# A change to a kernel

A Trainium2 kernel in raw Bass for eight cores. Each change is traced through the code before it is run; then its result is given, and at the end why.

## The inputs

The reference program's inputs, by name, type and shape, before any split over the cores:

~~~text
L0_attn_x: float32 [2, 4096, 2048]
L0_attn_w_dq: float32 [2048, 128]
L0_attn_gamma_q: float32 [128]
L0_attn_w_uq: float32 [128, 2048]
L0_attn_w_dkv: float32 [2048, 192]
L0_attn_gamma_kv: float32 [128]
L0_attn_w_ukv: float32 [128, 1280]
L0_attn_w_o: float32 [4096, 2048]
L0_ffn_w_up: float32 [4096, 2048]
L0_ffn_w_down: float32 [2048, 4096]
~~~

## The kernel

This version passes the check below. Parts that the changes do not touch are left out, as marked.

~~~python
import contextlib
import numpy as np
import ml_dtypes
import concourse.bass as bass
import concourse.mybir as mybir
from concourse.bass_utils import run_bass_kernel_spmd
F32 = mybir.dt.float32
BF16 = mybir.dt.bfloat16
I32 = mybir.dt.int32
AF = mybir.ActivationFunctionType
ALU = mybir.AluOpType
AX = mybir.AxisListType
BFD = ml_dtypes.bfloat16
B, S, D = 2, 4096, 2048
H, NKV = 16, 4
CQ, QN, QR = 128, 96, 32
CKV, KR = 128, 64
KN, VD = 64, 256
THETA = 1e4
EPS = 1e-5
CSC = float(1.0 / np.sqrt(128.0))
P = 128
NCH = 8
OWN = 8
IFF = 2 * D
NPC = 64
class Counts:
# ... lines 28 to 31 left out
    def up(self, sem, *name, by=1):
        self.n[sem] = self.n.get(sem, 0) + by
        if name:
            self.at[(sem,) + name] = self.n[sem]
    def __call__(self, sem, *name):
        if self.known is None:
            return 1
        return self.known[(sem,) + name]
    def now(self, sem):
        return self.n.get(sem, 0)
def ap3(tensor, off, dims, row=0):
    return bass.AP(tensor, off + row * dims[0][0], dims)
class Pair:
    def __init__(self, n, tiles, diag, first, last):
        self.n, self.tiles, self.diag, self.first, self.last = n, tiles, diag, first, last
        self.width = max(o + w for _, _, o, w in tiles)
# ... lines 48 to 59 left out
PAIRS = attention_pairs()
# ... lines 61 to 73 left out
SLOT, LAND, PRIOR = {}, {}, {}
# ... lines 75 to 82 left out
def build_program():
    first = Counts()
# ... lines 85 to 87 left out
def _write(c):
# ... lines 89 to 97 left out
    wuq_p = din("wuq_p", (CQ, 2048))
    wuk = din("wuk", (CKV, NKV * KN))
    wuv_t = din("wuv_t", (P, 8 * CKV))
    wo_pc = din("wo_pc", (32, P, D))
    w_pc = din("w_pc", (NPC, P, D))
    gq_col = din("gq_col", (CQ, 1))
    gkv_col = din("gkv_col", (CKV, 1))
    gkv_bc = din("gkv_bc", (P, CKV))
    ropeK = din("ropeK", (NCH, P, 512))
    ropeQ = din("ropeQ", (P, OWN * 64))
    mask32 = din("mask32", (P, 32), BF16)
    iden_b = din("iden_b", (P, P), BF16)
    sel_b = din("sel_b", (P, 132), BF16)
    ones_b = din("ones_b", (P, P), BF16)
    ones_f = din("ones_f", (P, P))
# ... lines 113 to 117 left out
    def sem(name):
        return top.enter_context(nc.semaphore(name))
    with top:
# ... lines 121 to 127 left out
        R_W = region(65536)
        R_Q = region(32768)
        R_Y = region(32768)
        R_R = region(24576)
        R_K = region(32768)
        R_I = region(16384)
        R_S = region(4096)
        Q4 = [at(f"q4_{i}", D, BF16, R_Q + 4096 * i) for i in range(OWN)]
# ... lines 136 to 141 left out
        wuvb = at("wuvb", 8 * CKV, BF16, R_Y + 24576 + 6144)
        o_ = R_W
# ... lines 144 to 146 left out
        wuqb = at("wuqb", D, BF16, o_ + 34816)
        qtok = at("qtok", D, BF16, o_ + 38912)
        rkt = [at(f"rkt{i}", 512, F32, o_ + 43008 + 2048 * i) for i in range(2)]
        rqt = at("rqt", OWN * 64, F32, o_ + 47104)
# ... lines 151 to 156 left out
        cqb = at("cqb", P, BF16, o_ + 56832)
        cqT = at("cqT", P, BF16, o_ + 57088)
        wukb = at("wukb", 256, BF16, o_ + 57344)
        wukf = at("wukf", 256, F32, o_ + 57856)
        gbc = at("gbc", CKV, F32, o_ + 58880)
        gqc = at("gqc", 1, F32, o_ + 59392)
        gkc = at("gkc", 1, F32, o_ + 59424)
        gw0 = at("gw0", 8, F32, o_ + 59456)
        selb = at("selb", 132, BF16, o_ + 59520)
        xo = [at(f"xo{i}", 512, BF16, o_ + 59808 + 1024 * i) for i in range(4)]
        ksq = at("ksq", D, BF16, R_I)
        qsq = at("qsq", D, BF16, R_I + 4096)
        wuqf = at("wuqf", D, F32, R_I + 8192)
        wuvf = at("wuvf", 8 * CKV, F32, R_S)
# ... lines 171 to 186 left out
        iden = small("iden", P, BF16)
        onesb = small("onesb", P, BF16)
        onesf = small("onesf", P)
        maskb = small("maskb", 32, BF16)
# ... lines 191 to 194 left out
        km = small("km", 8)
        qm = small("qm", 8)
        kmx = small("kmx", 1)
        rt = small("rt", 8)
        ex = small("ex", 32)
        negB = small("negB", 32)
        rec = small("rec", 8)
        supv, rsupv, sdnv, rsdnv = small("supv", 1), small("rsupv", 1), small("sdnv", 1), small("rsdnv", 1)
        srow1, srow2 = small("srow1", OWN), small("srow2", OWN)
        hm = small("hm", OWN * 8)
        sc = small("sc", 48)
        mv = small("mv", OWN * 2)
        mv1 = small("mv1", OWN * 2)
        bst = small("bst", OWN * 24)
        bst1 = bst
        assert end[0] <= nc.sbuf_usable_end, end[0] - nc.sbuf_usable_end
        ps = top.enter_context(nc.psum_tensor("ps", [P, 4096], F32))
        psb = ps.bitcast(BF16)
        def bank(b):
            return ps[:, b * 512:(b + 1) * 512]
        def bankb(b):
# ... lines 216 to 221 stand in the diff
        spilled = [sem(f"x1_spilled{t}") for t in range(4)]
        res_landed = [sem(f"res_landed{t}") for t in range(4)]
        out_stored = sem("out_stored")
        pe1, dve1, act1, pool1 = sem("pe_kv"), sem("dve_kv"), sem("act_kv"), sem("pool_kv")
# ... lines 226 to 232 stand in the diff
                    yield from ((2 * p_, 0), (2 * p_ + 1, 0), (2 * p_, 1), (2 * p_ + 1, 1))
            else:
                for half in range(2):
                    for q in range(OWN):
                        yield q, half
        T_AFTER_UP = {4: 0, 6: 1}
        T_AFTER_DOWN = {(0, 0): 2, (0, 1): 3, (2, 0): 4, (2, 1): 5, (4, 0): 6, (4, 1): 7}
        def consumed(e, item):
            kind, k = item
            if kind == "x":
                e.wait_ge(pool1, c("pool1", "x", k))
            elif kind == "wo":
                e.wait_ge(pool2, c("pool2", "wo", k))
            elif kind == "ws" and k < 48:
                e.wait_ge(dve2, c("dve2", "ws", k))
            elif kind == "ws":
# ... lines 249 to 251 left out
        def landed(e, item):
            e.wait_ge(ring_landed[SLOT[item]], LAND[item])
        with nc.Block() as blk:
            @blk.sync
            def _(s):
                sources = {"x": x_pc, "wo": wo_pc, "ws": w_pc, "wf": w_pc}
                def piece(item):
                    if PRIOR[item]:
                        consumed(s, PRIOR[item])
                    s.dma_start(out=ring[SLOT[item]][:], in_=sources[item[0]][item[1]]
                                ).then_inc(ring_landed[SLOT[item]], 16)
# ... lines 263 to 268 stand in the diff
                residual(0)
                residual(1)
                for k in (48, 49):
                    piece(("ws", k))
                s.wait_ge(pe2, c("pe2", "pv", len(PAIRS) - 1))
# ... lines 274 to 302 left out
                s.wait_ge(out_stored, 16 * OWN)
            @blk.gpsimd
            def _(p):
                p.dma_start(out=wdkvb[:], in_=wdkv_t).then_inc(wts, 16)
                p.dma_start(out=wdqb[:], in_=wdq_t).then_inc(wts, 16)
                for n in range(32):
                    landed(p, ("x", n))
                    if n >= 4:
                        p.wait_ge(pe1, c("pe1", "x", n - 4))
                    src = ring[SLOT[("x", n)]]
                    p.tensor_copy(ap3(xo[n % 4], 0, [[512, P], [P, 4], [32, 4], [1, 32]]),
                                  ap3(src, 0, [[D, P], [512, 4], [P, 4], [1, 32]])).then_inc(pool1, 1)
                    c.up("pool1")
                    p.tensor_copy(xT[n % 6][:], src[:]).then_inc(pool1, 1)
                    c.up("pool1", "x", n)
                p.wait_ge(pe1, c("pe1", "T", NCH - 1))
                p.memset(ap3(zt, 0, [[S, P], [P, 32]]), 1.0).then_inc(pool1, 1)
                c.up("pool1", "z")
                for n in range(32):
# ... lines 322 to 324 left out
                    elif n == 0:
                        p.wait_ge(pe1, c("pe1", "qn", NCH - 1))
# ... lines 327 to 339 left out
                for t in range(OWN):
# ... lines 341 to 345 left out
                    for n in {5: (0, 1), 6: (2,), 7: (3,)}.get(t, ()):
# ... lines 347 to 357 left out
                for q in range(OWN):
                    hround(q)
                    for n in {0: (35,), 4: (36, 37, 38, 39)}.get(q, ()):
                        clip(n)
                for n in range(40, NPC):
                    clip(n)
            @blk.tensor
            def _(e):
                def main(r, k):
                    at0 = (r % 2) * 1024
# ... lines 368 to 374 stand in the diff
                        dc = 4 * k + q_
                        for j in range(4):
                            if j == 2:
                                e.matmul(ps[:, at0 + 384:at0 + 512],
                                         xo[n % 4][:, q_ * P:(q_ + 1) * P],
                                         wdqb[:, dc * P:(dc + 1) * P], start=False, stop=dc == 15)
                            o_ = at0 + (j // 2) * 512 + (j % 2) * 192
                            i = e.matmul(ps[:, o_:o_ + 192], xT[n % 6][:, q_ * 512 + j * P:q_ * 512 + (j + 1) * P],
                                         wdkvb[:, dc * 192:(dc + 1) * 192], start=dc == 0 and j % 2 == 0,
                                         stop=dc == 15 and j == 3)
                    i.then_inc(pe1, 1)
                    c.up("pe1", "x", n)
                def turn(r):
# ... lines 388 to 462 stand in the diff
                            rhs = ap3(Q4[i_], g * 512 + 32 * j, [[D, P], [P, 4], [1, P - 32 * j]])
                        else:
                            rhs = Q4[i_][:, g * 512:(g + 1) * 512]
                        i = e.matmul(ps[:, at0 + o_:at0 + o_ + w], Kf[:, ko:ko + P], rhs, start=True, stop=True)
                    i.then_inc(pe2, 1)
                    c.up("pe2", "s", k)
                def values(k):
                    p_ = PAIRS[k]
                    e.wait_ge(act2, c("act2", "exp", k))
                    if p_.diag:
# ... lines 473 to 478 stand in the diff
                        i = e.matmul(dst, zt[:, kt * P:(kt + 1) * P], E[k % 3][:, o_:o_ + w],
                                     start=p_.first and a == 0, stop=p_.last and a == 1)
                    i.then_inc(pe2, 1)
                    c.up("pe2", "pv", k)
                def unit(u):
                    h, k = u // 4, u % 4
                    if k == 0:
# ... lines 486 to 491 stand in the diff
                    i.then_inc(pe2, 1)
                    c.up("pe2", "wunit", u)
                def sums(n):
# ... lines 495 to 500 stand in the diff
                    i.then_inc(pe2, 1)
                    c.up("pe2", "l", n)
                def spread(n):
                    e.wait_ge(dve2, c("dve2", "dg", n))
                    e.matmul(bank(7), onesb[:], dg[n % 2][:], start=True, stop=True).then_inc(pe2, 1)
                    c.up("pe2", "bc", n)
# ... lines 507 to 521 stand in the diff
                        spread(spread_at[k])
                    if k in sums_at:
                        sums(sums_at[k])
                    if k < NP_:
                        values(k)
                def out(t, k):
                    if t:
                        e.wait_ge(dve3, c("dve3", "y", t - 1, k))
                    elif k == 0:
# ... lines 531 to 533 left out
                    for h in range(H):
                        i = e.matmul(bank(k), Q4[t][:, h * P:(h + 1) * P], Wp[h][:, k * 512:(k + 1) * 512],
# ... lines 536 to 551 left out
                for t in range(OWN):
                    for k in range(4):
                        out(t, k)
                        if t == 0 and k == 0:
                            e.wait_ge(dve3, c("dve3", "wtu"))
                            e.matmul(bank(7)[:, 0:2], onesf[:], wt[:, 0:2], start=True, stop=True).then_inc(pe3, 1)
# ... lines 558 to 592 left out
                def up(ic, q):
                    if ic:
                        e.wait_ge(act4_, c("act", "relu", ic - 1, q))
                    else:
                        e.wait_ge(dve3, c("dve3", "xT", q))
                        e.wait_ge(act3, c("act3", "xT", q))
                        if q < 4:
                            e.wait_ge(dve3, c("dve3", "y", 7, q))
                        elif q == 6:
                            e.wait_ge(dve3, c("dve3", "xT", 7))
                        elif q == 7:
                            e.wait_ge(dve4_, c("dve", "sd"))
                    matmuls(q, lambda k: xqT[q][:, k * P:(k + 1) * P], ic, True, True, q == 7, "up", ic, q)
                xturn(6)
                for q in range(OWN):
                    if q == 4:
                        xturn(7)
                    if q == 6:
                        e.wait_ge(dve3, c("dve3", "wtd"))
                        e.wait_ge(act3, c("act3", "xT", 7))
                        e.matmul(bank(7)[:, 0:2], onesf[:], wt[:, 2:4], start=True, stop=True).then_inc(pe4_, 1)
                        c.up("pe", "sd")
                    up(0, q)
                for ic in range(1, 8):
                    for q in range(OWN):
# ... lines 618 to 620 left out
                for oc in range(4):
                    for q, half in order(oc):
                        if half == 0 and oc:
                            e.wait_ge(dve4_, c("dve", "y", oc - 1, q))
                        elif half == 0:
# ... lines 626 to 632 left out
            def _(v):
                def done1(ins, *name):
                    ins.then_inc(dve1, 1)
                    c.up("dve1", *name)
                def own1():
# ... lines 638 to 651 stand in the diff
                    v.wait_ge(pe1, c("pe1", "x", 4 * r + 3))
                    for k, o_ in enumerate(spots):
                        done1(v.bn_stats(bsA[:, 6 * k:6 * k + 6], ps[:, o_:o_ + P]))
                    own1()
                    if r:
                        v.wait_ge(act1, c("act1", "rstd", r - 1))
                    for k in range(5):
                        done1(v.bn_aggr(mvA[:, 2 * k:2 * k + 2], bsA[:, 6 * k:6 * k + 6]))
                    own1()
                    var = ap3(mvA, 1, [[20, P], [2, 5]])
                    done1(v.tensor_scalar(var, var, float(EPS), None, op0=ALU.add), "var", r)
                    rk = rkt[r % 2]
                    v.wait_ge(rk_landed[r % 2], 16 * (r // 2 + 1))
                    done1(v.tensor_tensor(ap3(kt1, 0, [[256, P], [128, 2], [64, 2], [1, 64]]),
                                          ap3(ps, at0 + P, [[4096, P], [512, 2], [192, 2], [1, 64]]),
                                          ap3(rk, 0, [[512, P], [128, 2], [64, 2], [1, 64]]), op=ALU.mult))
                    for odd in range(2):
                        done1(v.tensor_tensor(ap3(kt2, odd, [[256, P], [128, 2], [64, 2], [2, 32]]),
                                              ap3(ps, at0 + P + 1 - odd, [[4096, P], [512, 2], [192, 2], [2, 32]]),
                                              ap3(rk, 256 + odd, [[512, P], [128, 2], [64, 2], [2, 32]]), op=ALU.mult))
                    own1()
                    if r:
                        v.wait_ge(pe1, c("pe1", "T", r - 1))
                    done1(v.tensor_tensor(krb[:], kt1[:], kt2[:], op=ALU.add), "krope", r)
                    v.wait_ge(act1, c("act1", "rstd", r))
                    for k, o_ in enumerate(spots):
                        dst = zt[:, (4 * r + k) * P:(4 * r + k + 1) * P] if k < 4 else cqb[:]
                        done1(v.tensor_scalar(dst, ps[:, o_:o_ + P], mvA[:, 2 * k:2 * k + 1], mvA[:, 2 * k + 1:2 * k + 2],
                                              op0=ALU.subtract, op1=ALU.mult), *(("z", r) if k == 4 else ()))
                def turned(r):
                    v.wait_ge(pe1, c("pe1", "T", r))
                    if r:
                        v.wait_ge(pe1, c("pe1", "kn", r - 1))
# ... lines 685 to 691 stand in the diff
                    v.wait_ge(pe1, c("pe1", "uq", r))
                    C_ = ap3(rqt, r * 64, [[OWN * 64, P], [0, H], [1, 32]])
                    done1(v.tensor_tensor(ap3(qt1, 0, [[512, P], [32, H], [1, 32]]),
                                          ap3(ps, 7 * 512, [[4096, P], [32, H], [1, 32]]), C_, op=ALU.mult))
                    for odd in range(2):
                        done1(v.tensor_tensor(ap3(qt2, odd, [[512, P], [32, H], [2, 16]]),
                                              ap3(ps, 7 * 512 + 1 - odd, [[4096, P], [32, H], [2, 16]]),
                                              ap3(rqt, r * 64 + 32 + odd, [[OWN * 64, P], [0, H], [2, 16]]), op=ALU.mult))
                    own1()
                    if r:
                        v.wait_ge(pe1, c("pe1", "qT", r - 1))
                    done1(v.tensor_tensor(ap3(qtok, 96, [[D, P], [P, H], [1, 32]]),
                                          ap3(qt1, 0, [[512, P], [32, H], [1, 32]]),
# ... lines 705 to 737 stand in the diff
                m3 = ap3(maskb, 0, [[32, P], [0, 4], [1, 32]])
                def mask(k):
                    v.wait_ge(act2, c("act2", "exp", k))
                    for a, (kt, j, o_, w) in enumerate(PAIRS[k].tiles):
                        e3 = ap3(E[k % 3], o_, [[1024, P], [w // 4, 4], [1, 32]])
                        done2(v.tensor_tensor(e3, e3, m3, op=ALU.mult), *(("mask", k) if a else ()))
                def unnormed(n):
# ... lines 745 to 748 left out
                    done2(v.tensor_copy(Ob[n % 2][:], bank(4 + n % 2)), "o", n)
                def weigh(n):
# ... lines 751 to 754 left out
                    done2(v.reciprocal(r_, bank(7)[:, 0:4]))
                    v.wait_ge(dve2, c.now("dve2"))
                    if n >= 2:
                        v.wait_ge(pe2, c("pe2", "bc", n - 2))
                    done2(v.tensor_tensor(ap3(dg[n % 2], 0, [[512, P], [P, 4], [1, P]]),
                                          ap3(iden, 0, [[P, P], [0, 4], [1, P]]),
                                          ap3(rec, n % 2 * 4, [[8, P], [1, 4], [0, P]]), op=ALU.mult), "dg", n)
                def normed(n):
                    v.wait_ge(pe2, c("pe2", "bc", n))
                    v.wait_ge(dve2, c("dve2", "o", n))
                    done2(v.tensor_tensor(Q4[n // 4][:, n % 4 * 512:(n % 4 + 1) * 512], Ob[n % 2][:], bank(7), op=ALU.mult),
                          "ot", n)
                def wunit(u):
                    v.wait_ge(pe2, c("pe2", "wunit", u))
                    done2(v.tensor_copy(Wp[u // 4][:, u % 4 * 512:(u % 4 + 1) * 512], bank(6)), "wp", u)
                def wsums(k):
                    item = ("ws", k)
                    landed(v, item)
                    done2(v.tensor_reduce(wsum[:, k:k + 1], ring[SLOT[item]][:], axis=AX.X, op=ALU.add,
                                          apply_absolute_value=True), "ws", k)
                o_at = {LAST_OF[n] + 1: n for n in range(32)}
                weigh_at = {LAST_OF[n] + 2: n for n in range(32)}
                ot_at = {LAST_OF[n] + 4: n for n in range(32)}
# ... lines 778 to 783 stand in the diff
                        normed(ot_at[k])
                    if k in weigh_at:
                        weigh(weigh_at[k])
                    if k - 1 in UNIT_AT:
# ... lines 788 to 793 left out
                def own3():
                    v.wait_ge(dve3, c.now("dve3"))
# ... lines 796 to 798 left out
                def scale(out, k, dn, own):
# ... lines 800 to 803 left out
                def wint(n):
                    landed(v, ("wf", n))
                    s_ = SLOT[("wf", n)]
                    done(v.tensor_scalar(ringi[s_][:], ring[s_][:], (rsupv if n < 32 else rsdnv)[:], None, op0=ALU.mult),
# ... lines 808 to 816 left out
                v.wait_ge(dve2, c.now("dve2"))
# ... lines 818 to 820 left out
                for t in range(OWN):
# ... lines 822 to 838 left out
                    v.wait_ge(act3, c("act3", "rstd", t))
# ... lines 840 to 857 left out
                wmean("sd", sdnv, rsdnv, done, lambda: v.wait_ge(dve4_, c.now("dve")), "sd")
                def own():
                    v.wait_ge(dve4_, c.now("dve"))
# ... lines 861 to 912 left out
                for oc in range(4):
                    for q in range(OWN):
                        if oc or q >= 2:
                            down(oc, q)
                        for n in wint_after.get((oc, q), ()):
                            wint(n)
                        if oc == 3:
# ... lines 920 to 924 left out
                            v.wait_ge(act4_, c("act", "rstd", q))
                            own()
                            done(v.tensor_scalar(y2[q][:], y2[q][:], mv[:, q * 2:q * 2 + 1], mv[:, q * 2 + 1:q * 2 + 2],
                                                 op0=ALU.subtract, op1=ALU.mult), "out", q)
            @blk.scalar
            def _(a):
# ... lines 931 to 945 stand in the diff
                    done1(a.activation(var, var, AF.Ln))
                    a.wait_ge(act1, c.now("act1"))
# ... lines 948 to 955 stand in the diff
                    done1(a.activation(qsq[:], Q4[r][:], AF.Square), "qsq", r)
                def keys(r):
                    a.wait_ge(pe1, c("pe1", "kn", r))
                    for odd in range(2):
# ... lines 960 to 966 stand in the diff
                    done1(a.activation(ksq[:], Kf[:, r * D:(r + 1) * D], AF.Square), "ksq", r)
                def queries(r):
                    a.wait_ge(pe1, c("pe1", "uq", r))
                    if r:
                        a.wait_ge(pe1, c("pe1", "qT", r - 1))
# ... lines 972 to 995 stand in the diff
                    at0 = (k % 2) * 1024
                    a.activation(E[k % 3][:, 0:p_.width], ps[:, at0:at0 + p_.width], AF.Exp, scale=CSC,
                                 bias=negB[:, p_.n:p_.n + 1]).then_inc(act2, 1)
                    c.up("act2", "exp", k)
# ... lines 1000 to 1002 left out
                def wsums(k):
                    item = ("ws", k)
                    landed(a, item)
                    done3(a.activation(ring[SLOT[item]][:], ring[SLOT[item]][:], AF.Abs, accum_out=wsum[:, k:k + 1]), "ws", k)
                def xcopy(t):
                    a.wait_ge(pe3, c("pe3", "xT", t, 1))
                    done3(a.activation(xqT[t][:, 1024:2048], bankb(7), AF.Copy), "xT", t)
# ... lines 1010 to 1012 left out
                for t in range(OWN):
# ... lines 1014 to 1017 left out
                    done3(a.activation(r_, r_, AF.Ln))
                    a.wait_ge(act3, c.now("act3"))
                    done3(a.activation(r_, r_, AF.Exp, scale=-0.5), "rstd", t)
                    for k in rest.get(t, ()):
# ... lines 1022 to 1030 left out
                def relu(ic, q):
                    k = ic * OWN + q
                    a.wait_ge(pe4_, c("pe", "up", ic, q))
                    if k >= 2:
                        a.wait_ge(dve4_, c("dve", "h", (k - 2) // OWN, (k - 2) % OWN))
# ... lines 1036 to 1049 left out
                for q in range(OWN):
# ... lines 1051 to 1053 left out
                    a.wait_ge(act4_, c.now("act"))
# ... lines 1055 to 1058 left out
def _host_inputs(inputs, core):
# ... lines 1060 to 1066 left out
    up = np.asarray(inputs["L0_ffn_w_up"], np.float32)
# ... lines 1068 to 1098 left out
    wuv = w_ukv[:, NKV * KN:].reshape(CKV, 8, P).transpose(2, 1, 0).reshape(P, 8 * CKV)
# ... lines 1100 to 1129 left out
~~~

## The check

Each version is built for the chip and then run in the instruction-level simulator with its race detector on. The run must end, and the outputs must be finite and agree with the reference within bounds. A version can fail by a data race, a semaphore race, a deadlock, NaN or inf, wrong values, a read of memory that it has not written, or a refusal by the build. The simulator fills memory that was never written with NaN and refuses most reads of bytes that still belong to an earlier tile.

## Change 1, to the kernel above

~~~diff
--- before.py
+++ after.py
@@ -216,6 +216,7 @@
             return psb[:, b * 1024:(b + 1) * 1024]
         consts = sem("consts_landed")
         wts = sem("weights_landed")
+        wuq_landed, wuv_landed = sem("wuq_landed"), sem("wuv_landed")
         rk_landed = [sem(f"rk_landed{i}") for i in range(2)]
         ring_landed = [sem(f"ring_landed{i}") for i in range(5)]
         xres_landed = [sem(f"xres_landed{t}") for t in range(OWN)]
@@ -226,7 +227,13 @@
         pe2, dve2, act2, pool2 = sem("pe_att"), sem("dve_att"), sem("act_att"), sem("pool_att")
         pe3, dve3, act3, pool3 = sem("pe_out"), sem("dve_out"), sem("act_out"), sem("pool_out")
         pe4_, dve4_, act4_, pool4_ = sem("ffn_pe"), sem("ffn_dve"), sem("ffn_act"), sem("ffn_pool")
-        NCONST, NWTS = 12 * 16, 2 * 16
+        NCONST, NWTS = 10 * 16, 2 * 16
+        FEW = 6
+        BOUNDS = ((0, FEW), (FEW, OWN))
+        BOUND_BANK = (1, 6)
+        NORM_BANK = {("k", r): 7 if r < 7 else 3 for r in range(NCH)}
+        NORM_BANK.update({("q", r): {5: 0, 6: 3, 7: 6}.get(r, 4) for r in range(NCH)})
+        assert all(PAIRS[k].width <= 512 for k in range(1, 11, 2)), "bank 3 is free up to pair 11"
         def order(oc):
             if oc in (0, 3):
                 for p_ in range(4):
@@ -263,6 +270,8 @@
                 def residual(t):
                     s.dma_start(out=y1[t][:], in_=x_own[t * P:(t + 1) * P, :]).then_inc(xres_landed[t], 16)
                 for item in STREAM[:N5]:
+                    if item == ("x", 2):
+                        s.wait_ge(wts, NWTS)
                     piece(item)
                 consumed(s, RING_END[3])
                 consumed(s, RING_END[4])
@@ -368,7 +377,7 @@
                     if r == 0 and k == 0:
                         e.wait_ge(wts, NWTS)
                     if r >= 2 and k == 0:
-                        e.wait_ge(dve1, c("dve1", "z", r - 2))
+                        e.wait_ge(dve1, c("dve1", "cqT", r - 2))
                     n = 4 * r + k
                     e.wait_ge(pool1, c("pool1", "x", n))
                     for q_ in range(4):
@@ -388,75 +397,105 @@
                     e.wait_ge(dve1, c("dve1", "z", r))
                     if r:
                         e.wait_ge(act1, c("act1", "uq", r - 1, 0))
-                        e.wait_ge(dve1, c("dve1", "kred", r - 1))
                     else:
                         e.wait_ge(consts, NCONST)
                     for j in range(4):
                         e.transpose(bankb(4)[:, j * P:(j + 1) * P], zt[:, (4 * r + j) * P:(4 * r + j + 1) * P], iden[:])
                         e.transpose(psb[64:128, 4 * 1024 + 512 + j * P:4 * 1024 + 512 + (j + 1) * P],
                                     krb[:, j * 64:(j + 1) * 64], iden[:])
-                    e.transpose(bankb(7)[:, 0:P], cqb[:], iden[:]).then_inc(pe1, 1)
+                    o_ = 2 * ((r % 2) * 1024 + 896)
+                    e.transpose(psb[:, o_:o_ + P], cqb[:], iden[:]).then_inc(pe1, 1)
                     c.up("pe1", "T", r)
                 def knope(r):
                     e.wait_ge(dve1, c("dve1", "zT", r))
                     if r:
-                        e.wait_ge(dve1, c("dve1", "qred", r - 1))
+                        e.wait_ge(dve1, c("dve1", "qT", r - 1))
+                        e.wait_ge(act1, c("act1", "qc", r - 1))
                     e.matmul(bank(5), wukb[:, 0:128], zT[:], start=True, stop=True)
                     e.matmul(bank(6), wukb[:, 128:256], zT[:], start=True, stop=True).then_inc(pe1, 1)
                     c.up("pe1", "kn", r)
                 def uq(r):
-                    e.wait_ge(dve1, c("dve1", "cqT", r))
+                    e.wait_ge(dve1, c("dve1", "kr", r))
+                    if r:
+                        e.wait_ge(dve1, c("dve1", "kred", r - 1))
+                    if 2 <= r < 7:
+                        e.wait_ge(dve1, c("dve1", "qred", r - 2))
                     e.matmul(bank(7), cqT[:], wuqb[:, 1536:2048], start=True, stop=True)
+                    e.matmul(bank(4), cqT[:], wuqb[:, 0:512], start=True, stop=True)
                     e.wait_ge(act1, c("act1", "kn", r))
-                    e.wait_ge(dve1, c("dve1", "kr", r))
-                    for k in range(3):
+                    for k in (1, 2):
                         i = e.matmul(bank(4 + k), cqT[:], wuqb[:, k * 512:(k + 1) * 512], start=True, stop=True)
                     i.then_inc(pe1, 1)
                     c.up("pe1", "uq", r)
-                def knorm(r):
+                def qturn(r):
                     e.wait_ge(dve1, c("dve1", "qrope", r))
-                    e.wait_ge(act1, c("act1", "ksq", r))
-                    for g in range(NKV):
-                        i = e.matmul(bank(7), selb[:, 3 - g:131 - g], ksq[:, g * 512:(g + 1) * 512], start=g == 0, stop=g == 3)
-                    i.then_inc(pe1, 1)
-                    c.up("pe1", "kn2", r)
-                def qturn(r):
                     e.wait_ge(act1, c("act1", "uq", r, 2))
                     for h in range(H):
                         i = e.transpose(bankb(5 + h // 8)[:, h % 8 * P:(h % 8 + 1) * P], qtok[:, h * P:(h + 1) * P], iden[:])
                     i.then_inc(pe1, 1)
                     c.up("pe1", "qT", r)
+                def knorm(r):
+                    if r < 7:
+                        e.wait_ge(dve1, c("dve1", "qrope", r))
+                    else:
+                        e.wait_ge(dve1, c("dve1", "qred", 6))
+                    e.wait_ge(act1, c("act1", "ksq", r))
+                    for g in range(NKV):
+                        i = e.matmul(bank(NORM_BANK["k", r]), selb[:, 3 - g:131 - g], ksq[:, g * 512:(g + 1) * 512],
+                                     start=g == 0, stop=g == 3)
+                    i.then_inc(pe1, 1)
+                    c.up("pe1", "kn2", r)
                 def qnorm(r):
                     e.wait_ge(act1, c("act1", "qsq", r))
+                    if r < 5:
+                        e.wait_ge(dve1, c("dve1", "kr", r + 2))
+                    elif r < 7:
+                        e.wait_ge(dve1, c("dve1", "cqT", r + 1))
+                    else:
+                        e.wait_ge(act1, c("act1", "qc", 7))
                     for g in range(NKV):
-                        i = e.matmul(bank(5), selb[:, 3 - g:131 - g], qsq[:, g * 512:(g + 1) * 512], start=g == 0, stop=g == 3)
+                        i = e.matmul(bank(NORM_BANK["q", r]), selb[:, 3 - g:131 - g], qsq[:, g * 512:(g + 1) * 512],
+                                     start=g == 0, stop=g == 3)
                     i.then_inc(pe1, 1)
                     c.up("pe1", "qn", r)
-                for r in range(NCH + 2):
-                    for k in range(4):
-                        if r < NCH:
-                            main(r, k)
-                        if k == 0 and r >= 2:
-                            knorm(r - 2)
-                            qturn(r - 2)
-                        if 1 <= r <= NCH:
-                            if k == 1:
-                                turn(r - 1)
-                            if k == 2:
-                                knope(r - 1)
-                            if k == 3:
-                                uq(r - 1)
-                        if k == 1 and r >= 2:
-                            qnorm(r - 2)
-                e.wait_ge(dve1, c("dve1", "bound"))
-                e.matmul(bank(4)[:, 0:32], onesf[0:4, :], ex[0:4, :], start=True, stop=True).then_inc(pe1, 1)
-                c.up("pe1", "bound")
+                def bound(b):
+                    lo, hi = BOUNDS[b]
+                    e.wait_ge(dve1, c("dve1", "bound", b))
+                    e.matmul(bank(BOUND_BANK[b])[:, 4 * lo:4 * hi], onesf[0:4, :], ex[0:4, 4 * lo:4 * hi],
+                             start=True, stop=True).then_inc(pe1, 1)
+                    c.up("pe1", "bound", b)
+                for r in range(NCH):
+                    main(r, 0)
+                    if r >= 2:
+                        uq(r - 2)
+                    main(r, 1)
+                    main(r, 2)
+                    if r >= 1:
+                        turn(r - 1)
+                    main(r, 3)
+                    if r >= 2:
+                        qturn(r - 2)
+                        knorm(r - 2)
+                    if r >= 3:
+                        qnorm(r - 3)
+                    if r >= 1:
+                        knope(r - 1)
+                uq(6)
+                qnorm(5)
+                turn(7)
+                qturn(6)
+                knorm(6)
+                knope(7)
+                bound(0)
+                uq(7)
                 def scores(k):
                     p_ = PAIRS[k]
                     i_, g = p_.n // 4, p_.n % 4
                     at0 = (k % 2) * 1024
                     if k >= 2:
                         e.wait_ge(act2, c("act2", "exp", k - 2))
+                    if k == 11:
+                        e.wait_ge(dve1, c("dve1", "kred", 7))
                     for kt, j, o_, w in p_.tiles:
                         ko = (kt // 4) * D + g * 512 + (kt % 4) * P
                         if j:
@@ -473,6 +512,8 @@
                         e.wait_ge(dve2, c("dve2", "mask", k))
                     if p_.first and p_.n >= 2:
                         e.wait_ge(dve2, c("dve2", "o", p_.n - 2))
+                    elif p_.first:
+                        e.wait_ge(*((dve1, c("dve1", "qT", 7)) if p_.n else (act1, c("act1", "uq", 7, 0))))
                     ob = (4 + p_.n % 2) * 512
                     for a, (kt, j, o_, w) in enumerate(p_.tiles):
                         dst = ap3(ps, ob + 32 * j, [[4096, P], [P, 4], [1, P - 32 * j]]) if j else ps[:, ob:ob + 512]
@@ -486,6 +527,8 @@
                         e.wait_ge(pool2, c("pool2", "wo", 2 * h + 1))
                     if u:
                         e.wait_ge(dve2, c("dve2", "wp", u - 1))
+                    else:
+                        e.wait_ge(dve1, c("dve1", "negB", 1))
                     for half in range(2):
                         i = e.matmul(bank(6), wuvb[:, (h // 4 * 2 + half) * P:(h // 4 * 2 + half + 1) * P],
                                      wob[(2 * h + half) % 4][:, k * 512:(k + 1) * 512], start=half == 0, stop=half == 1)
@@ -495,6 +538,8 @@
                     e.wait_ge(dve2, c("dve2", "o", n))
                     if n:
                         e.wait_ge(dve2, c("dve2", "ot", n - 1))
+                    else:
+                        e.wait_ge(dve1, c("dve1", "qrope", 7))
                     for b in range(4):
                         i = e.matmul(bank(7)[:, b:b + 1], Ob[n % 2][0:1, b * P:(b + 1) * P], onesb[0:1, 0:1],
                                      start=True, stop=True)
@@ -507,15 +552,25 @@
                 sums_at = {LAST_OF[n] + 2: n for n in range(32)}
                 spread_at = {LAST_OF[n] + 4: n for n in range(32)}
                 NP_ = len(PAIRS)
-                e.wait_ge(dve1, c("dve1", "negB"))
-                e.wait_ge(pool1, c("pool1", "z"))
+                e.wait_ge(dve1, c("dve1", "negB", 0))
+                e.wait_ge(dve1, c("dve1", "cqT", 7))
                 scores(0)
                 scores(1)
+                qturn(7)
+                e.wait_ge(pool1, c("pool1", "z"))
                 for k in range(NP_ + 5):
                     if k < NP_:
                         e.wait_ge(act2, c("act2", "exp", k))
                     if k + 2 < NP_:
                         scores(k + 2)
+                    if k == 1:
+                        qnorm(6)
+                    elif k == 4:
+                        knorm(7)
+                    elif k == 6:
+                        qnorm(7)
+                    elif k == 12:
+                        bound(1)
                     if k in UNIT_AT:
                         unit(UNIT_AT[k])
                     if k in spread_at:
@@ -638,14 +693,18 @@
                     v.wait_ge(dve1, c.now("dve1"))
                 v.wait_ge(consts, NCONST)
                 done1(v.tensor_scalar(wukb[:], wukf[:], gkc[:], None, op0=ALU.mult))
-                done1(v.tensor_scalar(wuqb[:], wuqf[:], gqc[:], None, op0=ALU.mult))
-                w3 = ap3(wuvf, 0, [[1024, P], [P, 8], [1, P]])
-                done1(v.tensor_tensor(w3, w3, ap3(gbc, 0, [[P, P], [0, 8], [1, P]]), op=ALU.mult))
-                own1()
-                done1(v.tensor_copy(gw0[:], ap3(wuvf, 0, [[1024, P], [P, 8]])))
-                own1()
-                done1(v.tensor_tensor(ap3(wuvb, 0, [[1024, P], [P, 8], [1, P]]), w3,
-                                      ap3(gw0, 0, [[8, P], [1, 8], [0, P]]), op=ALU.subtract), "weights")
+                def wuq_scaled():
+                    v.wait_ge(wuq_landed, 16)
+                    done1(v.tensor_scalar(wuqb[:], wuqf[:], gqc[:], None, op0=ALU.mult))
+                def wuv_scaled():
+                    v.wait_ge(wuv_landed, 16)
+                    w3 = ap3(wuvf, 0, [[1024, P], [P, 8], [1, P]])
+                    done1(v.tensor_tensor(w3, w3, ap3(gbc, 0, [[P, P], [0, 8], [1, P]]), op=ALU.mult))
+                    own1()
+                    done1(v.tensor_copy(gw0[:], ap3(wuvf, 0, [[1024, P], [P, 8]])))
+                    own1()
+                    done1(v.tensor_tensor(ap3(wuvb, 0, [[1024, P], [P, 8], [1, P]]), w3,
+                                          ap3(gw0, 0, [[8, P], [1, 8], [0, P]]), op=ALU.subtract), "wuv")
                 def norm(r):
                     at0 = (r % 2) * 1024
                     spots = [at0, at0 + 192, at0 + 512, at0 + 704, at0 + 384]
@@ -685,7 +744,8 @@
                     done1(v.tensor_copy(zT[:], bankb(4)[:, 0:512]), "zT", r)
                     if r:
                         v.wait_ge(pe1, c("pe1", "uq", r - 1))
-                    done1(v.tensor_copy(cqT[:], bankb(7)[:, 0:P]), "cqT", r)
+                    o_ = 2 * ((r % 2) * 1024 + 896)
+                    done1(v.tensor_copy(cqT[:], psb[:, o_:o_ + P]), "cqT", r)
                     done1(v.tensor_copy(ap3(Kf, r * D, [[NCH * D, 64], [512, 4], [1, 512]], 64),
                                         ap3(psb, 4 * 1024 + 512, [[8192, 64], [0, 4], [1, 512]], 64)), "kr", r)
                 def qrope(r):
@@ -705,33 +765,52 @@
                                           ap3(qt2, 0, [[512, P], [32, H], [1, 32]]), op=ALU.add), "qrope", r)
                 def kred(r):
                     v.wait_ge(pe1, c("pe1", "kn2", r))
-                    done1(v.tensor_reduce(km[0:4, r:r + 1], bank(7)[0:4, :], axis=AX.X, op=ALU.max), "kred", r)
+                    done1(v.tensor_reduce(km[0:4, r:r + 1], bank(NORM_BANK["k", r])[0:4, :], axis=AX.X, op=ALU.max), "kred", r)
                 def qcopy(r):
                     v.wait_ge(pe1, c("pe1", "qT", r))
                     done1(v.tensor_copy(Q4[r][:, 0:1024], bankb(5)), "qT", r)
                 def qred(r):
                     v.wait_ge(pe1, c("pe1", "qn", r))
-                    done1(v.tensor_reduce(qm[0:4, r:r + 1], bank(5)[0:4, :], axis=AX.X, op=ALU.max), "qred", r)
-                for r in range(1, NCH + 2):
+                    done1(v.tensor_reduce(qm[0:4, r:r + 1], bank(NORM_BANK["q", r])[0:4, :], axis=AX.X, op=ALU.max), "qred", r)
+                def bound_of(b):
+                    lo, hi = BOUNDS[b]
+                    own1()
+                    done1(v.tensor_reduce(kmx[0:4, :], km[0:4, 0:hi], axis=AX.X, op=ALU.max))
+                    own1()
+                    done1(v.tensor_scalar(rt[0:4, lo:hi], qm[0:4, lo:hi], kmx[0:4, 0:1], None, op0=ALU.mult), "kq2", b)
+                def bound_rows(b):
+                    lo, hi = BOUNDS[b]
+                    v.wait_ge(act1, c("act1", "root", b))
+                    done1(v.tensor_tensor(ap3(ex, 4 * lo, [[32, 4], [4, hi - lo], [1, 4]]),
+                                          ap3(rt, lo, [[8, 4], [1, hi - lo], [0, 4]]),
+                                          ap3(iden, 0, [[P, 4], [0, hi - lo], [1, 4]]), op=ALU.mult), "bound", b)
+                def bound_spread(b):
+                    lo, hi = BOUNDS[b]
+                    v.wait_ge(pe1, c("pe1", "bound", b))
+                    done1(v.tensor_scalar(negB[:, 4 * lo:4 * hi], bank(BOUND_BANK[b])[:, 4 * lo:4 * hi], -CSC, None,
+                                          op0=ALU.mult), "negB", b)
+                for r in range(1, NCH):
+                    norm(r - 1)
+                    if r == 1:
+                        wuq_scaled()
                     if r >= 2:
+                        qrope(r - 2)
+                    turned(r - 1)
+                    if r >= 2:
+                        qcopy(r - 2)
                         kred(r - 2)
-                        qcopy(r - 2)
-                    if r <= NCH:
-                        norm(r - 1)
-                        turned(r - 1)
-                    if r >= 2:
-                        qred(r - 2)
-                    if r <= NCH:
-                        qrope(r - 1)
-                own1()
-                done1(v.tensor_reduce(kmx[0:4, :], km[0:4, :], axis=AX.X, op=ALU.max))
-                own1()
-                done1(v.tensor_scalar(rt[0:4, :], qm[0:4, :], kmx[0:4, 0:1], None, op0=ALU.mult), "kq2")
-                v.wait_ge(act1, c("act1", "root"))
-                done1(v.tensor_tensor(ap3(ex, 0, [[32, 4], [4, 8], [1, 4]]), ap3(rt, 0, [[8, 4], [1, 8], [0, 4]]),
-                                      ap3(iden, 0, [[P, 4], [0, 8], [1, 4]]), op=ALU.mult), "bound")
-                v.wait_ge(pe1, c("pe1", "bound"))
-                done1(v.tensor_scalar(negB[:], bank(4)[:, 0:32], -CSC, None, op0=ALU.mult), "negB")
+                    if r >= 3:
+                        qred(r - 3)
+                norm(7)
+                qred(5)
+                bound_of(0)
+                qrope(6)
+                bound_rows(0)
+                turned(7)
+                qcopy(6)
+                kred(6)
+                bound_spread(0)
+                qrope(7)
                 def done2(ins, *name):
                     ins.then_inc(dve2, 1)
                     c.up("dve2", *name)
@@ -778,6 +857,21 @@
                 for k in range(len(PAIRS) + 5):
                     if k < len(PAIRS) and PAIRS[k].diag:
                         mask(k)
+                    if k == 0:
+                        qcopy(7)
+                    elif k == 2:
+                        qred(6)
+                    elif k == 5:
+                        kred(7)
+                    elif k == 7:
+                        qred(7)
+                        bound_of(1)
+                    elif k == 9:
+                        wuv_scaled()
+                    elif k == 10:
+                        bound_rows(1)
+                    elif k == 13:
+                        bound_spread(1)
                     if k in o_at:
                         unnormed(o_at[k])
                     if k in ot_at:
@@ -931,15 +1025,17 @@
                 def done1(ins, *name):
                     ins.then_inc(act1, 1)
                     c.up("act1", *name)
-                for dst, src in [(wukf, wuk), (gkc, gkv_col), (gqc, gq_col), (wuqf, wuq_p), (wuvf, wuv_t), (gbc, gkv_bc),
-                                 (iden, iden_b), (rqt, ropeQ), (selb, sel_b), (onesb, ones_b)]:
-                    a.dma_start(out=dst[:], in_=src).then_inc(consts, 16)
-                a.dma_start(out=onesf[:], in_=ones_f).then_inc(consts, 16)
-                a.dma_start(out=maskb[:], in_=mask32).then_inc(consts, 16)
                 def table(r):
                     if r >= 2:
                         a.wait_ge(dve1, c("dve1", "krope", r - 2))
                     a.dma_start(out=rkt[r % 2][:], in_=ropeK[r]).then_inc(rk_landed[r % 2], 16)
+                table(0)
+                for dst, src in [(iden, iden_b), (wukf, wuk), (gkc, gkv_col), (gqc, gq_col), (selb, sel_b), (rqt, ropeQ),
+                                 (onesf, ones_f), (onesb, ones_b), (maskb, mask32), (gbc, gkv_bc)]:
+                    a.dma_start(out=dst[:], in_=src).then_inc(consts, 16)
+                table(1)
+                a.wait_ge(wts, NWTS)
+                a.dma_start(out=wuqf[:], in_=wuq_p).then_inc(wuq_landed, 16)
                 def rstd(r):
                     var = ap3(mvA, 1, [[20, P], [2, 5]])
                     a.wait_ge(dve1, c("dve1", "var", r))
@@ -948,8 +1044,9 @@
                     done1(a.activation(var, var, AF.Exp, scale=-0.5), "rstd", r)
                 def qcopy(r):
                     a.wait_ge(pe1, c("pe1", "qT", r))
-                    done1(a.activation(Q4[r][:, 1024:2048], bankb(6), AF.Copy))
-                    a.wait_ge(act1, c.now("act1"))
+                    done1(a.activation(Q4[r][:, 1024:2048], bankb(6), AF.Copy), "qc", r)
+                def qsquare(r):
+                    a.wait_ge(act1, c("act1", "qc", r))
                     a.wait_ge(dve1, c("dve1", "qT", r))
                     if r:
                         a.wait_ge(pe1, c("pe1", "qn", r - 1))
@@ -960,7 +1057,8 @@
                         done1(a.activation(ap3(Kf, r * D + odd * 512, [[NCH * D, 64], [1024, 2], [1, 512]]),
                                            ap3(ps, 5 * 512, [[4096, 64], [512, 2], [1, 512]], 64 * odd), AF.Copy),
                               *(("kn", r) if odd else ()))
-                    a.wait_ge(act1, c.now("act1"))
+                def ksquare(r):
+                    a.wait_ge(act1, c("act1", "kn", r))
                     a.wait_ge(dve1, c("dve1", "kr", r))
                     if r:
                         a.wait_ge(pe1, c("pe1", "kn2", r - 1))
@@ -972,24 +1070,42 @@
                     for k in range(3):
                         done1(a.activation(ap3(qtok, 32 * k, [[D, P], [P, H], [1, 32]]),
                                            ap3(ps, (4 + k) * 512, [[4096, P], [32, H], [1, 32]]), AF.Copy), "uq", r, k)
-                table(0)
-                table(1)
-                for r in range(1, NCH + 2):
-                    if r <= NCH:
-                        rstd(r - 1)
-                        if r + 1 < NCH:
-                            table(r + 1)
+                def root(b):
+                    lo, hi = BOUNDS[b]
+                    a.wait_ge(dve1, c("dve1", "kq2", b))
+                    done1(a.activation(rt[0:4, lo:hi], rt[0:4, lo:hi], AF.Ln))
+                    a.wait_ge(act1, c.now("act1"))
+                    done1(a.activation(rt[0:4, lo:hi], rt[0:4, lo:hi], AF.Exp, scale=0.5), "root", b)
+                for r in range(1, NCH):
+                    rstd(r - 1)
+                    if r + 1 < NCH:
+                        table(r + 1)
+                    if r == 4:
+                        a.dma_start(out=wuvf[:], in_=wuv_t).then_inc(wuv_landed, 16)
                     if r >= 2:
+                        queries(r - 2)
+                        ksquare(r - 2)
                         qcopy(r - 2)
-                    if r <= NCH:
-                        keys(r - 1)
-                        queries(r - 1)
-                a.wait_ge(dve1, c("dve1", "kq2"))
-                done1(a.activation(rt[0:4, :], rt[0:4, :], AF.Ln))
-                a.wait_ge(act1, c.now("act1"))
-                done1(a.activation(rt[0:4, :], rt[0:4, :], AF.Exp, scale=0.5), "root")
-                a.wait_ge(dve1, c("dve1", "negB"))
+                        qsquare(r - 2)
+                    keys(r - 1)
+                rstd(7)
+                queries(6)
+                root(0)
+                ksquare(6)
+                qcopy(6)
+                keys(7)
+                qsquare(6)
+                queries(7)
                 for k, p_ in enumerate(PAIRS):
+                    if k == 2:
+                        qcopy(7)
+                        ksquare(7)
+                    elif k == 4:
+                        qsquare(7)
+                    elif k == 9:
+                        root(1)
+                    if p_.first and p_.n % 4 == 0 and p_.n // 4 in (0, FEW):
+                        a.wait_ge(dve1, c("dve1", "negB", p_.n // 4 // FEW))
                     a.wait_ge(pe2, c("pe2", "s", k))
                     if k >= 3:
                         a.wait_ge(pe2, c("pe2", "pv", k - 3))
~~~

### Trace

1. The hunks in order.
 - Semaphores `wuq_landed` and `wuv_landed` are new.
 - `NCONST` becomes 160. `FEW`, `BOUNDS`, `BOUND_BANK` and `NORM_BANK` appear.
 - SP waits for `wts` before `("x", 2)`.
 - PE `main` waits on `cqT` instead of `z`. The cq transpose moves from bank 7 to column at0+896. `uq`, `qturn`, `knorm`, `qnorm` and `knope` are re-ordered with new waits. `bound` is split in two.
 - The attention loop takes in `qnorm(6)`, `knorm(7)`, `qnorm(7)` and `bound(1)`, with new waits in `scores`, `values`, `unit` and `sums`.
 - DVE: the weight scaling is split into `wuq_scaled` (r=1) and `wuv_scaled` (pair 9). The bound is split, and the tail runs inside pairs 0 to 13.
 - ACT: the DMAs are re-ordered, with `wuvf` loaded at r=4. `qsquare`, `ksquare` and `root(b)` are split out, and the tail runs at pairs 2, 4 and 9.

2. Constants. The new list is iden, wukf, gkc, gqc, selb, rqt, onesf, onesb, maskb, gbc: ten DMAs, 160. `wuqf` and `wuvf` have their own semaphores, each waited at the full 16. `uq(0)` waits for `kr` 0, which DVE counts after `wuq_scaled`. Closed.

3. Does the cq transpose hit live data? The four z/k blocks end at at0+704+192 = at0+896. 128 bf16 values fill 64 fp32 columns, to at0+960. It is issued after `z` r, which follows every DVE read of that parity, and `main(r+2)` waits for `cqT` r. Closed.

4. Bank 4 at iteration r=4. `uq(2)` waits for `kr` 2 and `qred` 0. `turn(3)` waits for ACT `uq` 2,0. `qnorm(1)` waits for `kr` 3. `uq(3)` then waits for `qred` 1. `qnorm(4)` is the last norm there, and `uq(6)` waits for `qred` 4. Closed.

5. Banks 5, 6 and 7. `knope(r)` waits for `qT` and `qc` r-1, `uq` for ACT `kn` r, `qturn` for ACT `uq` r,2. In bank 7, `knorm(r)` waits for `qrope` r, and `uq(r+1)` for `kred` r. `sums(0)` waits for `qrope` 7, and `uq(7)` had waited for `kred` 6. Closed.

6. The tail banks. `qnorm(5)` takes bank 0 after `cqT` 6. `bound(0)` takes bank 1, and `scores(0)` waits for `negB` 0. `qnorm(6)` takes bank 3 after `cqT` 7, `knorm(7)` waits for `qred` 6, and `scores(11)` for `kred` 7. The assertion keeps odd pairs up to 9 in bank 2. `qnorm(7)` takes bank 6 after `qc` 7; `bound(1)` follows `qred` 7 through the DVE, and `unit(0)` waits for `negB` 1. Values for n=0 and n=1 wait for ACT `uq` 7,0 and DVE `qT` 7. Closed.

7. Can the tail deadlock? PE ends with uq(6), qnorm(5), turn(7), qturn(6), knorm(6), knope(7), bound(0), uq(7). DVE gives z 7, qred 5, kq2 0, qrope 6, bound 0, turned(7), qcopy(6), kred(6). ACT's root(0) follows queries(6), which needs only `uq` 6. No cycle. In the loop, ACT pair 4 needs `qn` 6 (PE trip 1), PE trip 4 needs `qred` 6 (DVE trip 2), PE trip 6 needs `qsq` 7 (ACT pair 4), ACT pair 9 needs `kq2` 1 (DVE trip 7), and PE trip 12 needs DVE trip 10. All point backwards. The keys of `UNIT_AT` are left out; a key below 12 would stop PE on `negB` 1. That stays open.

8. The bound's mathematics. Bound 0 uses km and qm of 0 to 5, complete after `kred(5)` and `qred(5)`. Bound 1 uses all eight km and qm 6, 7. ACT waits at n=0 and n=24, and 24//4//6 = 1. Closed.

9. Late reads of phase-one buffers. `ksq`, `qsq` and `wuqf` lie in `R_I`. The pool's first `wo` work waits for `pe1 "qn"` 7, which now comes at PE trip 6, after `knorm(7)`. `qtok`, `selb` and `gbc` lie in `R_W`; the first `Wp` write follows `unit(0)`, hence `negB` 1, hence `wuv_scaled` on the DVE. Closed.

10. `wuvf = at("wuvf", 8 * CKV, F32, R_S)` fills all 4096 bytes of `R_S`. It used to be consumed before `norm(0)`; now it is read and rewritten at DVE trip 9. Do attention buffers share `R_S`? The definitions of `Ob`, `dg`, `E`, `wob` and `Wp` are left out, but sizes bound the answer.
 - `Wp`: 16 x 4096 = 65536, all of `R_W`. `wob`: 4 x 4096 = 16384, all of `R_I`. `Kf` and `Q4`: 32768 each, all of `R_K` and `R_Q`.
 - Five ring slots of 8192 (40960), `zt` (8192), `E` (3 x 2048 = 6144) and `wuvb` (2048) make 57344, exactly `R_R` + `R_Y` (24576 + 32768).
 - `Ob` (2 x 1024) and `dg` (2 x 1024) make 4096, the size of `R_S`.

11. Could `Ob` and `dg` be `small` tensors instead? The regions add up to 65536 + 3 x 32768 + 24576 + 16384 + 4096 = 208896. The Trainium skill's SBUF page gives about 208 KiB usable, leaving about 4,000. The printed small tensors take about 2.9 KB (iden 256, onesb 256, onesf 512, bst 768, hm 256, sc 192 and others), so another 4096 does not fit. On the printed sizes `R_S` is the only place left, though its line is not printed.

12. When are they touched? The bank 3 assertion fits two pairs for each of n=0 to 3, so `LAST_OF[0]` = 1. DVE writes `Ob[0]` at trip 2 and `dg[0]` at trip 3. No DVE wait on `wuv_landed` comes before trip 9, so no wait on that semaphore orders the `Ob[0]` write after the `wuvf` DMA. At trip 9, `wuv_scaled` multiplies `w3` in place over all 4096 bytes, while the PE read for `spread(2)` (5 + 4 = 9) may be in flight; no `pe2` wait covers it. The weights would be overwritten as well, but the unordered accesses come first.

13. Weighing. The bank moves, counts and wait chains close, apart from the hidden keys of `UNIT_AT`. The serious place is the late life of `wuvf` in `R_S`, which the space sum puts under `Ob` and `dg`. With that placement the race exists on every schedule, at the first `Ob` write, ahead of any wrong value. The hidden definition leaves some room for a pass. The forecast is a data race.

Verdict before the run: it fails with a data race (chance of passing: 30 in 100).

### Result

The version failed with a data race.

~~~text
RaceCondition: Single-core race (core 0)
READ(wuvf_97) without proper synchronization with prior op WRITE(dg0_120) which is DVE instruction #275, but this READ is only synchronized with DVE instructions through #274.
Prior Instruction I-8908 : DVE TensorTensor out=[dt.bfloat16@dg0_120_set:[[512, 128], [1, 512]]] in=[dt.bfloat16@iden_160_set:[[128, 128], [0, 4], [1, 128]], dt.float32@rec_174_set:[[8, 128], [1, 4], [0, 128]]] op=AluOpType.mult  update:S[dve_att]++1
Current Instruction I-8920 : DVE TensorTensor out=[dt.float32@wuvf_97_set:[[1024, 128], [1, 1024]]] in=[dt.float32@wuvf_97_set:[[1024, 128], [1, 1024]], dt.float32@gbc_85_set:[[128, 128], [0, 8], [1, 128]]] op=AluOpType.mult  update:S[dve_kv]++1
~~~

## Trying a fix

Step 12, on step 10's placement: DVE #275 writes `dg0_120`, counted on `dve_att`; I-8920, the first multiply of `wuv_scaled`, counts on `dve_kv` and waits only for `wuv_landed`. `wuvf` needs to be consumed within phase one, after its DMA at ACT r=4 and before `weigh(0)`.

~~~diff
--- before.py
+++ after.py
@@ -794,4 +794,6 @@
                     if r == 1:
                         wuq_scaled()
+                    elif r == 6:
+                        wuv_scaled()
                     if r >= 2:
                         qrope(r - 2)
@@ -867,6 +869,4 @@
                         qred(7)
                         bound_of(1)
-                    elif k == 9:
-                        wuv_scaled()
                     elif k == 10:
                         bound_rows(1)
~~~

At DVE r=6 the ACT load issued at r=4 needs only `krope` 3, so its wait closes no cycle. The later `own1()` in `bound_of(0)` covers every access to `wuvf` before `Ob` or `dg` is written, and `negB` 1 still follows `wuvb`. No space or total changes. The risks are hidden phase-one use of `R_S` and a key of `UNIT_AT` below 12; both look small. Chance of passing: 85 in 100.

The patched version passed the check.

The run confirms that the patched order clears the race and that no second fault stops the check; it was not run on a chip. The patch cures the fault, and gives up only the scaling's place in the attention loop. "needs only `krope` 3" is false: `rstd(3)` before the load waits for `var` 3, besides the earlier ACT waits; all precede DVE r=6. A call at r=5 would also follow them.

## Why change 1 failed

The deciding rule is the message's: a read needs synchronization with the prior write to its bytes, even on one engine. The Trainium skill's VectorE page agrees that the DRAIN does not make a same-engine read-after-write safe. Before the change, `wuvf` was consumed before `norm(0)`, and later `own1()` waits stood between that and the first `dg` write.

A chip would be harmed whatever the timing of this pair: by pair 9 `weigh` has overwritten part of `wuvf`, so `wuvb` would be built from wrong weights, and the in-place multiply can also rewrite a `dg` that the PE has still to read.

The trace in hindsight. Steps 10 to 12 decided it: the space sum put `dg` under `wuvf`, and the message confirms that overlap.

Step 13 is false in placing the race "at the first `Ob` write", "ahead of any wrong value", and so is the end of step 12, that the unordered accesses come first: the run reported the race at I-8920, after `dg` had been written over `wuvf`. The message does not name the DMA, so the DMA pair of step 12 is not confirmed. Step 12 named the in-place multiply, but sought its missing order in PE reads; the lacking wait was on the DVE's own write.

Placing `Ob` and `dg` rested on left-out definitions; `dg` is now settled, `Ob` is not named by the message. The keys of `UNIT_AT` also stood open; the patched version keeps `negB` 1 before `unit(0)` and passes, so there is no deadlock there.

To carry over. When a change delays the last use of a buffer placed at a fixed region offset, find every other buffer that shares its bytes and is written later, and check that its first write still comes, by a wait or an explicit drain, after the delayed use.
